# A change to a kernel

A Trainium2 kernel in raw Bass. Each change is traced through the code before it is run; then its result is given, and at the end why.

## The inputs

From the reference program:

~~~python
kernel_name = 'mk_gnn_ffn_d4_gnn_r16_f6a6ba'
~~~

The reference program's inputs, by name, type and shape:

~~~text
x: float32 [3125, 256]
src: int32 [50000]
dst: int32 [50000]
edge_weight: float32 [50000]
L0_ffn_Wg: float32 [256, 8]
L0_ffn_bg: float32 [8]
L0_ffn_bias: float32 [8]
L0_ffn_W1: float32 [8, 256, 512]
L0_ffn_b1: float32 [8, 512]
L0_ffn_W2: float32 [8, 512, 256]
L0_ffn_b2: float32 [8, 256]
L1_gnn_W1: float32 [256, 256]
L1_gnn_att_src1: float32 [1, 4, 64]
L1_gnn_att_dst1: float32 [1, 4, 64]
L1_gnn_b1: float32 [256]
L1_gnn_W2: float32 [256, 256]
L1_gnn_att_src2: float32 [1, 4, 64]
L1_gnn_att_dst2: float32 [1, 4, 64]
L1_gnn_b2: float32 [256]
L1_ffn_router_w: float32 [8, 256]
L1_ffn_w1: float32 [8, 256, 256]
L1_ffn_b1: float32 [8, 256]
L1_ffn_w2: float32 [8, 256, 256]
L1_ffn_b2: float32 [8, 256]
L2_gnn_W: float32 [256, 256]
L2_gnn_b: float32 [256]
L2_gnn_W1: float32 [256, 256]
L2_gnn_b1: float32 [256]
L2_gnn_W2: float32 [256, 256]
L2_gnn_b2: float32 [256]
L2_ffn_W_gat: float32 [256, 16]
L2_ffn_att_src: float32 [4, 4]
L2_ffn_att_dst: float32 [4, 4]
L2_ffn_b_gat: float32 [16]
L2_ffn_ln_gamma: float32 [16]
L2_ffn_ln_beta: float32 [16]
L2_ffn_W1: float32 [4, 256, 512]
L2_ffn_b1: float32 [4, 512]
L2_ffn_W2: float32 [4, 512, 256]
L2_ffn_b2: float32 [4, 256]
L2_ffn_edge_index: int32 [2, 65536]
L3_gnn_W1_l: float32 [256, 256]
L3_gnn_b1: float32 [256]
L3_gnn_W1_r: float32 [256, 256]
L3_gnn_W2_l: float32 [256, 256]
L3_gnn_b2: float32 [256]
L3_gnn_W2_r: float32 [256, 256]
L3_ffn_Wg: float32 [256, 8]
L3_ffn_bg: float32 [8]
L3_ffn_W1: float32 [8, 256, 1024]
L3_ffn_b1: float32 [8, 1024]
L3_ffn_W2: float32 [8, 1024, 256]
L3_ffn_b2: float32 [8, 256]
~~~

## The kernel

This version passes the check below. Parts that the changes do not touch are left out, as marked.

~~~python
import concourse.bass as bass
from concourse import mybir
from collections import namedtuple
from contextlib import ExitStack
F32 = mybir.dt.float32
F16 = mybir.dt.float16
I32 = mybir.dt.int32
U32 = mybir.dt.uint32
U16 = mybir.dt.uint16
ALU = mybir.AluOpType
ACT = mybir.ActivationFunctionType
AX = mybir.AxisListType.X
# ... lines 13 to 17 left out
P = 128
N = 3125
D = 256
KD = D // P
NT = -(-N // P)
NPAD = NT * P
# ... lines 24 to 26 left out
HEADS = 4
# ... lines 28 to 30 left out
GB = 4
# ... lines 32 to 34 left out
RING = 48
GUARD = 60.0
TT = 2 * P
EMAX = 8
# ... lines 39 to 52 left out
def program(nc, a, out):
    LA = Edges("by_src", 50000, 167, 2, False)
    LB = Edges("by_dst", 50000, 0, 0, False)
    LF = Edges("by_ffn_dst", 65536, 96, 1, True)
    TMAX = LF.tiles
    whole = ExitStack()
    with whole:
        scopes = [0]
        spent = []
        def scope(ctx):
# ... lines 63 to 68 left out
            def sb(name, shape, dt=F32):
                return ctx.enter_context(nc.sbuf_tensor(f"{name}_{n}", shape, dt))
            def pb(name, shape, dt=F32):
                return ctx.enter_context(nc.psum_tensor(f"{name}_{n}", shape, dt))
            def sem(name):
                s = nc.alloc_semaphore(f"{name}_{n}")
                ctx.callback(spent.append, s)
                return s
            return sb, pb, sem
        sb, _, sem = scope(whole)
        passed = sem("passed")
        def hold(eng, sem, value):
            eng.wait_ge(sem, value)
            eng.sem_inc(passed, 1)
        def linker(eng, sem, base=0):
# ... lines 84 to 92 left out
        X = sb("X", [P, NT + 1, D])
        ident = sb("ident", [P, P])
        iota_row = sb("iota_row", [P, P])
        before = sb("before", [P, P])
# ... lines 97 to 99 left out
        list_dram = {e.name: nc.dram_tensor(f"list_{e.name}", [e.rows, e.width], F32, kind="Internal").ap()
# ... lines 101 to 110 left out
        W1TAB = D + 1
        WGAT = D + HEADS
        WF = 16 + HEADS
        tab1 = [nc.dram_tensor(f"table_ones{i}", [NPAD, W1TAB], F32, kind="Internal").ap() for i in range(3)]
        tabg = [nc.dram_tensor(f"table_gat{i}", [NPAD, WGAT], F32, kind="Internal").ap() for i in range(2)]
        tabx = nc.dram_tensor("table_gcn", [NPAD, D], F32, kind="Internal").ap()
        tabf = nc.dram_tensor("table_ffn_gat", [NPAD, WF], F32, kind="Internal").ap()
        XD = nc.dram_tensor("rows_by_token", [NPAD, D], F32, kind="Internal").ap()
        YD = nc.dram_tensor("out_by_choice", [2 * NPAD + RT * TT, D], F32, kind="Internal").ap()
        kept = sb("kept", [P, EMAX, NT])
        XN = sb("XN", [P, NT, WGAT + HEADS])
# ... lines 122 to 131 left out
        wgt = {n: sb(f"w_{n}", [P, KD, w]) for n, w in shapes.items()}
        row = {n: sb(f"row_{n}", [P, w]) for n, w in (("gat2", D), ("gcn2", D), ("sage1", D), ("sage2", D), ("gatf", 16), ("gamma", 16), ("beta", 16),
# ... lines 134 to 175 left out
        def rank_scope(sb, pb, sem, e, psR, psT, psn, spare=None):
# ... lines 177 to 223 left out
            link(nc.vector.tensor_scalar(run[:, 0, :], v["psT"][0:NT, 0:C], 1.0 / MEMBER, None, ALU.mult))
# ... lines 225 to 286 left out
                m = nc.tensor.matmul(v["psT"][0:NT, 0:C], v["column"][:, b, :], v["mask"][:, b, :], start=(b == 0), stop=(b == NT - 1))
# ... lines 288 to 327 left out
        def join_quarters(link, e, room, bits, got, there, with_ids):
# ... lines 329 to 331 left out
            T = slice(0, e.tiles)
# ... lines 333 to 381 left out
        def unpack(link, e, room, pieces, HV, extra=None, with_ids=None):
# ... lines 383 to 385 left out
            T = slice(0, e.tiles)
# ... lines 387 to 398 left out
        def setup():
            with ExitStack() as ctx:
                sb, pb, sem = scope(ctx)
# ... lines 402 to 449 left out
                with nc.Block() as block:
# ... lines 451 to 486 left out
                    def _(pool):
                        tail = 50000 - whole_rows * LA.cols
                        nc.gpsimd.memset(key[LA.name][:, tail:], NT * P + P * 7).then_inc(pads, 1)
                        nc.gpsimd.memset(key[LB.name][:, tail:], NT * P + P * 7).then_inc(pads, 1)
# ... lines 491 to 502 left out
                        nc.gpsimd.memset(X[:, NT - 1:NT + 1, :].rearrange("p t d -> p (t d)"), 0.0).then_inc(own, 1)
                        nc.gpsimd.memset(eps[:, :], LN_EPS).then_inc(own, 1)
                        nc.gpsimd.memset(kept[:, :, :], 1.0).then_inc(own, 1)
                        pool.wait_ge(own, 3)
                        nc.gpsimd.memset(kept[:, :, 0:1], 0.0).then_inc(own, 1)
# ... lines 508 to 529 left out
                    def _(dve):
# ... lines 531 to 539 left out
                        for n, (e, dst) in enumerate(((LA, la), (LB, slot_of[LB.name]))):
                            def payload():
# ... lines 542 to 545 left out
                                if e is LA:
                                    link(nc.vector.tensor_copy(rec[:, :, 0], v["tk"][:, 0:BYP]))
                                    quarter_payload(link, v, ewi, parts)
                                    dve.sem_inc(split, 1)
# ... lines 550 to 559 left out
                            dve.sem_inc(spread, 1)
# ... lines 561 to 580 left out
                        join_quarters(link, LA, free[0], bits, [psV[:, k, 0:LA.tiles] for k in range(4)], there, lambda: dve.sem_inc(planed, 1))
# ... lines 582 to 584 left out
                        dve.sem_inc(ids_apart, 1)
# ... lines 586 to 588 left out
                    def _(act):
# ... lines 590 to 601 left out
                        for t in range(NT):
                            nc.scalar.activation(XN[:, t, 0:D], X[:, t, :], ACT.Copy, accum_out=total[:, t:t + 1]).then_inc(totalled, 1)
                        act.wait_ge(totalled, NT)
                        nc.scalar.activation(lower[:, :], total[:, :], ACT.Copy, scale=-1.0 / D).then_inc(lowered, 1)
                        act.wait_ge(lowered, 1)
                        for t in range(NT):
                            nc.scalar.activation(XN[:, t, 0:D], X[:, t, :], ACT.Identity, bias=lower[:, t:t + 1]).then_inc(centred, 1)
                        for t in range(NT):
# ... lines 610 to 612 left out
                            nc.scalar.activation(square[:, t % 2, :], XN[:, t, 0:D], ACT.Square, accum_out=squares[:, t:t + 1]).then_inc(squared, 1)
                        act.wait_ge(squared, NT)
                        nc.scalar.activation(sd[:, :], squares[:, :], ACT.Sqrt, bias=eps[:, 0:1], scale=1.0 / D).then_inc(rooted, 1)
                        act.wait_ge(scaling, 1)
                        for t in range(NT):
                            nc.scalar.activation(XN[:, t, 0:D], XN[:, t, 0:D], ACT.Copy, scale=rstd[:, t:t + 1]).then_inc(normed, 1)
# ... lines 619 to 655 left out
                        ids_by_tile(LA, apart, sel, psB).then_inc(ids_there, 1)
        setup()
        def by_tile(dram):
            return dram.rearrange("(t p) w -> p t w", p=P)
# ... lines 660 to 666 stand in the diff
                sb, pb, sem = scope(ctx)
                st, mv = sb("st", [P, 2, TG, 6]), sb("mv", [P, 2, TG, 2])
                sd, rstd = sb("sd", [P, 2, TG]), sb("rstd", [P, 2, TG])
# ... lines 670 to 676 stand in the diff
                    psL = pb("psL", [P, RL, 512])
                if small is not None:
                    sW, sn, sout, sbias = small
                    HALF = 13
                    psG = pb("psG", [P, 2, 512])
                folded = first is not None and first.hid is not None
                bias_out, bias_ready = sem("bias_out"), sem("bias_ready")
                if first is not None:
                    ats = sb("ats", [P, 4, KD, P])
                    psA = pb("psA", [P, 2, 512])
                    psY = pb("psY", [P, 2, 512])
                    if first.hid is not None:
                        hts = sb("hts", [P, 4, KD, P])
                        psH = pb("psH", [P, 4, P])
                if got is not None:
                    RING = 8
# ... lines 693 to 702 left out
                turned, copied, multd, kept = sem("turned"), sem("copied"), sem("multd"), sem("kept")
# ... lines 704 to 708 left out
                with nc.Block() as block:
                    if got is not None:
                        @block.sync
                        def _(sp):
# ... lines 713 to 716 left out
                            sp.wait_ge(stored, 16 * len(groups) * len(tables))
                    elif tables:
                        @block.sync
                        def _(sp):
                            for dram, src, w, when in tables:
                                for g, (t0, t1) in enumerate(groups):
                                    if when == "kept":
                                        sp.wait_ge(kept, t1)
                                    elif when == "small":
                                        sp.wait_ge(kept, 2)
# ... lines 727 to 729 left out
                            sp.wait_ge(stored, 16 * len(groups) * len(tables))
# ... lines 731 to 736 left out
                    def _(pe):
# ... lines 738 to 753 left out
                        def give(t):
# ... lines 755 to 762 left out
                            for k in range(KD):
                                m = nc.tensor.matmul(psY[:, t % 2, 0:D], src[:, t % 4, k, :], first.W[:, k, 0:D],
                                                     start=(k == 0), stop=(k == KD - 1))
                            m.then_inc(given, 1)
                        def turn_b(t):
                            pe.wait_ge(xs_ready, group_of[t] + 1)
                            if t >= RB:
                                pe.wait_ge(copied, t - RB + 1)
                            for k in range(KD):
                                m = nc.tensor.transpose(psT[:, t % RB, k * P:(k + 1) * P], rows(t)[:, k * P:(k + 1) * P], ident[:, :])
                            m.then_inc(turned, 1)
                        def mult_b(t):
                            pe.wait_ge(copied, t + 1)
                            if W is not None:
# ... lines 777 to 788 stand in the diff
                            for h in range(KD):
                                for k in range(KD):
                                    m = nc.tensor.matmul(psH[:, h, 0:1], first.hid[0][:, k, h * P:(h + 1) * P], first.col[:, k:k + 1],
                                                         start=(k == 0), stop=(k == KD - 1))
                            m.then_inc(bias_out, 1)
# ... lines 794 to 807 left out
                    def _(act):
# ... lines 809 to 812 left out
                        def copy_a(t):
# ... lines 814 to 816 left out
                            if first.col is None or folded:
                                nc.scalar.copy(ats[:, t % 4, :, :].rearrange("p k n -> p (k n)"), psA[:, t % 2, 0:D]).then_inc(copied_a, 1)
                            else:
                                for k in range(KD):
# ... lines 821 to 823 left out
                        def fire(t):
# ... lines 825 to 827 left out
                            if t >= 4:
                                act.wait_ge(given, t - 3)
                            for k in range(KD):
                                m = nc.scalar.activation(hts[:, t % 4, k, :], psH[:, k, :], ACT.Relu, bias=first.hid[1][:, k:k + 1])
# ... lines 832 to 854 stand in the diff
                        if ln and first is None:
                            root(0)
                        def store(g):
                            t0, t1 = groups[g]
                            for dram, src, w, when in tables:
                                if when == "kept":
                                    act.wait_ge(kept, t1)
# ... lines 862 to 881 left out
                        if att is not None:
                            act.wait_ge(scored, 1)
                            nc.scalar.activation(att.own[:, :, :], zo[:, :, :], ACT.Exp).then_inc(powered, 1)
                    @block.vector
                    def _(dve):
                        link = linker(dve, chain)
                        def widen(g):
                            t0, t1 = groups[g]
                            av = first.group(t0, t1)
                            nc.vector.tensor_tensor(av, av, first.scale[:, t0:t1].unsqueeze(2).to_broadcast([P, t1 - t0, D]), ALU.mult).then_inc(a_ready, 1)
# ... lines 892 to 909 left out
                        if degrees is not None:
                            link(nc.vector.tensor_scalar(deg[:, :], degrees, 0.0, None, ALU.is_gt))
                            nc.vector.tensor_scalar(safe[:, :], degrees, 2e-35, None, ALU.max).then_inc(safe_ready, 1)
                        if folded:
                            dve.wait_ge(bias_out, 1)
                            nc.vector.tensor_tensor(first.hid[1][:, :], first.hid[1][:, :], psH[:, 0:KD, 0], ALU.add).then_inc(bias_ready, 1)
                        if first is not None:
                            widen(0)
                        for g, (t0, t1) in enumerate(groups):
# ... lines 919 to 927 left out
                            if got is not None:
                                for t in range(t0, t1):
# ... lines 930 to 932 left out
                                    nc.vector.scalar_tensor_tensor(out=X[:, t, :], in0=land[:, t % RING, 1, :], scalar=GW[:, t, 1:2],
                                                                   in1=X[:, t, :], op0=ALU.mult, op1=ALU.add).then_inc(combined, 1)
# ... lines 935 to 953 left out
                        if small is not None:
                            dve.wait_ge(multd, NT)
                            for h in range(2):
# ... lines 957 to 965 left out
                                m.then_inc(kept, 1)
                            dve.wait_ge(kept, 2)
                        if att is not None:
                            if small is None:
                                dve.wait_ge(kept, NT)
                            c0 = width * att.c
# ... lines 972 to 980 left out
                            nc.vector.tensor_tensor(zo[:, :, :], zo[:, :, :], att.AD[:, :, HEADS:2 * HEADS], ALU.subtract).then_inc(scored, 1)
        def edge_sum(name, e, table, W, acc, begin, AD, c, each=None):
            with ExitStack() as ctx:
                sb, pb, sem = scope(ctx)
# ... lines 985 to 1003 left out
                with nc.Block() as block:
                    @block.scalar
                    def _(act):
                        def take_ids(i, k0):
# ... lines 1008 to 1013 left out
                            nc.scalar.copy(ids[:, k0 % DEEP, :], src).then_inc(ids_ready, 1)
                        def keep_turned(i, k0):
                            act.wait_ge(turned_s, k0 + 1 if i is None else i * DEEP + (k0 + 1))
                            nc.scalar.copy(St[:, k0 % GB, :, :].rearrange("p j n -> p (j n)"), psS[:, k0 % 2, :]).then_inc(turned_c, 1)
# ... lines 1018 to 1043 left out
                    def _(pool):
                        def gather(g):
                            for j in range(EG):
                                pool.indirect_dma_start(G[:, g, j, :], None, table,
                                                        bass.IndirectOffsetOnAxis(ids[:, g, j:j + 1], 0)).then_inc(gathered[g], 16)
# ... lines 1049 to 1055 left out
                    def _(pe):
# ... lines 1057 to 1069 left out
                        pe.sem_inc(summed, FREE)
                        pe.wait_ge(cleared, 1)
                        for j in range(EG):
                            nc.tensor.matmul(psM[:, j, 0:W], S[:, GB - 1, j, :], G[:, DEEP - 1, j, :], start=True, stop=True).then_inc(summed, 1)
# ... lines 1074 to 1079 left out
                        with pe.Fori(0, trips) as i:
                            for g in range(DEEP):
# ... lines 1082 to 1087 left out
                                for j in range(EG):
                                    pe.wait_ge(added, i * TRIP + (g * EG + j + 1 + EG))
                                    nc.tensor.matmul(psM[:, j, 0:W], S[:, g % GB, j, :], G[:, g, j, :], start=True, stop=True).then_inc(summed, 1)
                                fetch(i, g + 2, bl[g % GB * EG:(g % GB + 1) * EG])
                    @block.vector
                    def _(dve):
# ... lines 1094 to 1098 left out
                        def add_up(i, n0, b):
# ... lines 1100 to 1102 left out
                            nc.vector.tensor_tensor(ab, ab, psM[:, n0 % EG, 0:W], ALU.add).then_inc(added, 1)
# ... lines 1104 to 1119 left out
                        begin().then_inc(added, EG)
                        score(None, 0)
                        with dve.Fori(0, trips) as i:
                            for g in range(DEEP):
                                if g % GB == 0:
# ... lines 1125 to 1127 left out
                                    if each is not None:
                                        each(i * 2 + g // GB)
# ... lines 1130 to 1137 left out
                                for j in range(EG):
                                    make_s(i, g + AHEAD, j)
                        _, bl = nc.values_load_multi_w_load_instructions(
                            blk[e.name][0:1, e.tiles:e.tiles + EG], engines=[DVE], min_val=0, max_val=NT - 1,
# ... lines 1142 to 1148 stand in the diff
                sb, pb, sem = scope(ctx)
                ID, DL, WT = planes[e.name]
                ids = sb("ids", [P, GB, EG], I32)
                G = sb("G", [P, RING, W])
                S = sb("S", [P, GB, EG, P])
                psM = pb("psM", [P, EG, 512])
                flat = G[:, :, :].rearrange("p s w -> p (s w)")
                if job is not None:
                    HV = -(-job.e.tiles // 512)
                    HW = job.e.tiles // HV
# ... lines 1159 to 1165 left out
                    room = flat[:, 0:4 * job.e.tiles]
                    by_tile_too = job.e is not LF
                    if by_tile_too:
                        c0 = 4 * job.e.tiles
                        sel = flat[0:QUARTER, c0:c0 + 4 * job.e.whole].rearrange("p (c t) -> p c t", c=4)
                        c0 += 4 * job.e.whole
                        apart = flat[0:QUARTER, c0:c0 + 4 * P].rearrange("p (c n) -> p c n", c=4)
                ids_ready, s_ready = sem("ids_ready"), sem("s_ready")
                placed_p, placed_t, scaled, moved = sem("placed_p"), sem("placed_t"), sem("scaled"), sem("moved")
                sorted_all, unpacked = sem("sorted_all"), sem("unpacked")
                planed, turned_ids, ids_apart, ids_there = sem("planed"), sem("turned_ids"), sem("ids_apart"), sem("ids_there")
# ... lines 1177 to 1182 stand in the diff
                        sp.sem_inc(landed, GB)
                        if job is not None and job.extra is not None:
                            sp.dma_start(extra[:, :, :], job.extra.rearrange("(p t) r -> p t r", p=P)).then_inc(back, 16)
                            sp.wait_ge(back, 16)
                        with sp.Fori(0, TILES // GB) as i:
                            for g in range(GB):
                                sp.wait_ge(gathered[g], i * (16 * EG) + 16 * EG)
                                sp.sem_inc(landed, 1)
                        for k in range(TILES // GB * GB, TILES):
                            sp.wait_ge(gathered[k % GB], (k // GB + 1) * (16 * EG))
                            sp.sem_inc(landed, 1)
                    @block.scalar
                    def _(act):
                        def take_ids(i, k0):
# ... lines 1197 to 1199 left out
                            else:
                                act.wait_ge(summed, i * U + (k0 * EG + EG))
                                act.wait_ge(landed, i * GB + (k0 + 1))
                                src = tile_ids[e.name][:, bass.ds(i * U + k0 * EG, EG)]
                            nc.scalar.copy(ids[:, k0 % GB, :], src).then_inc(ids_ready, 1)
                        def pieces(n, ring):
                            act.wait_ge(placed_p, n + 1)
                            for k in range(2):
                                m = nc.scalar.activation(Pk[:, ring, k, :], Pp[:, ring, :], ACT.Copy, scale=job.piece(k, n))
                            m.then_inc(scaled, 1)
                        act.wait_ge(cleared, 1)
                        for k in range(AHEAD):
                            take_ids(None, k)
# ... lines 1213 to 1224 stand in the diff
                                    for j in range(EG):
                                        pieces(i * U + (g * EG + EG + j), (g + 1) % 2 * EG + j)
                    @block.gpsimd
                    def _(pool):
                        def gather(k):
                            for j in range(EG):
                                pool.indirect_dma_start(G[:, k % RG * EG + j, :], None, table,
                                                        bass.IndirectOffsetOnAxis(ids[:, k % GB, j:j + 1], 0)).then_inc(gathered[k % GB], 16)
                        with pool.Fori(0, TILES // RG) as i:
                            for k in range(RG):
                                hold(pool, ids_ready, i * RG + (k + 1))
# ... lines 1236 to 1240 left out
                    def _(pe):
# ... lines 1242 to 1254 left out
                        def products(i, g, at, due):
                            pe.wait_ge(s_ready, i * GB + (g + 1))
                            pe.wait_ge(landed, due[g])
                            for j in range(EG):
# ... lines 1259 to 1261 left out
                                if job is not None:
                                    carry(i * U + (g * EG + j), g % 2 * EG + j)
                        pe.sem_inc(summed, FREE)
                        pe.wait_ge(cleared, 1)
                        if job is not None:
                            bracket(True)
                        for j in range(EG):
                            nc.tensor.matmul(psM[:, j, 0:W], S[:, GB - 1, j, :], G[:, (GB - 1) * EG + j, :], start=True, stop=True).then_inc(summed, 1)
                        with pe.Fori(0, PAIRS) as i:
                            _, at = nc.values_load_multi_w_load_instructions(
                                slot[e.name][0:1, bass.ds(i * U, U)], engines=[PE], min_val=0, max_val=RING - 1,
                                skip_runtime_bounds_check_because="a tile's number modulo the ring")
# ... lines 1274 to 1279 stand in the diff
                            bracket(False).then_inc(sorted_all, 1)
                            if by_tile_too:
                                pe.wait_ge(planed, 1)
                                turn_ids(job.e, psM[:, 0, :]).then_inc(turned_ids, 1)
                                pe.wait_ge(ids_apart, 1)
                                ids_by_tile(job.e, apart, sel, psM[:, 1, :]).then_inc(ids_there, 1)
                    @block.vector
                    def _(dve):
                        def make_s(i, k0, j):
                            t = slice(k0 * EG + j, k0 * EG + j + 1) if i is None else bass.ds(i * U + (k0 * EG + j), 1)
# ... lines 1290 to 1295 left out
                        def place(n, ring):
                            nc.vector.tensor_scalar(Pp[:, ring, :], iota16[:, 0:P], job.pos(n), None, ALU.is_equal).then_inc(placed_p, 1)
                            nc.vector.tensor_scalar(Ot[:, ring, :], iota16[:, 0:job.e.tiles], job.tile(n), None, ALU.is_equal).then_inc(placed_t, 1)
                        def add_up(i, n0, b):
# ... lines 1300 to 1302 left out
                            nc.vector.tensor_tensor(ab, ab, psM[:, n0 % EG, 0:W], ALU.add).then_inc(added, 1)
# ... lines 1304 to 1310 left out
                        begun = begin()
                        if begun is None:
                            dve.sem_inc(added, EG)
                        else:
                            begun.then_inc(added, EG)
                        if job is not None:
# ... lines 1317 to 1329 stand in the diff
                                    if job is not None:
                                        dve.wait_ge(moved, i * U + (g * EG + j + 1))
                                        place(i * U + (g * EG + EG + j), (g + 1) % 2 * EG + j)
                        _, bl = nc.values_load_multi_w_load_instructions(
                            blk[e.name][0:1, e.tiles:e.tiles + EG], engines=[DVE], min_val=0, max_val=NT - 1,
# ... lines 1335 to 1337 left out
                        if job is not None:
# ... lines 1339 to 1343 left out
                            unpack(link, job.e, room, [psV[:, k, :, 0:HW] for k in range(2)], HV, None if extra is None else extra[:, :, 0],
                                   (lambda: dve.sem_inc(planed, 1)) if by_tile_too else None)
                            if by_tile_too:
# ... lines 1347 to 1349 left out
                                dve.sem_inc(ids_apart, 1)
                                dve.wait_ge(ids_there, 1)
                                link(nc.vector.tensor_copy(tile_ids[job.e.name][:, 0:job.e.whole], psM[:, 1, 0:job.e.whole]))
        def route(E, ranks_lf=False, early=None, keep_rows=False):
            with ExitStack() as ctx:
                sb, pb, sem = scope(ctx)
# ... lines 1356 to 1387 left out
                if ranks_lf:
# ... lines 1389 to 1391 left out
                    ranked = rank_scope(sb, pb, sem, LF, [psR[:, r, :] for r in range(2)], psN, psC,
# ... lines 1393 to 1396 left out
                with nc.Block() as block:
# ... lines 1398 to 1491 left out
                    def _(act):
# ... lines 1493 to 1496 left out
                        for c in range(2):
                            act.wait_ge(tiled, c + 1)
                            nc.scalar.activation(token[:, c, :, 1, :], in_tile[:, c, :, :], ACT.Copy, scale=choice_lo[:, c:c + 1]).then_inc(low_set, 1)
# ... lines 1500 to 1524 left out
        def experts(name, E, Hd, func, w1, b1, w2, b2, sorts=False, resid=False):
            nh = Hd // P
            T = routed_tiles(E)
# ... lines 1528 to 1531 left out
            with ExitStack() as ctx:
                sb, pb, sem = scope(ctx)
# ... lines 1534 to 1537 left out
                small, held1_in, held2_in = sem("small"), sem("held1_in"), sem("held2_in")
# ... lines 1539 to 1562 left out
                psT = pb("psT", [P, 2, KD, TT])
# ... lines 1564 to 1580 left out
                with nc.Block() as block:
# ... lines 1582 to 1609 left out
                    def _(pool):
# ... lines 1611 to 1621 left out
                        each = LF.by_pool // T
# ... lines 1623 to 1754 left out
        def combine_out():
            RING = 8
            with ExitStack() as ctx:
                sb, _, sem = scope(ctx)
                got = sb("got", [P, RING, 2, D])
# ... lines 1760 to 1762 left out
                with nc.Block() as block:
                    @block.sync
                    def _(sp):
                        for t in range(NT):
                            if t >= RING:
                                sp.wait_ge(done, t - RING + 1)
                            sp.dma_start(got[:, t % RING, :, :], choices[:, t, :, :]).then_inc(there[t % RING], 16)
                    @block.vector
                    def _(dve):
                        link = linker(dve, chain)
                        for t in range(NT):
# ... lines 1774 to 1776 left out
                            nc.vector.scalar_tensor_tensor(out=X[:, t, :], in0=got[:, t % RING, 1, :], scalar=GW[:, t, 1:2],
                                                           in1=X[:, t, :], op0=ALU.mult, op1=ALU.add).then_inc(done, 1)
                    @block.scalar
                    def _(act):
                        full = NT - 1
                        for t0 in range(0, full, 4):
                            act.wait_ge(done, t0 + 4)
                            act.dma_start(out[t0 * P:(t0 + 4) * P, :].rearrange("(t p) d -> p t d", p=P), X[:, t0:t0 + 4, :]).then_inc(stored, 16)
                        act.wait_ge(done, NT)
                        act.dma_start(out[full * P:N, :], X[0:LAST, full, :]).then_inc(stored, 16)
# ... lines 1787 to 1789 left out
        def xn_row(t):
            return XN[:, t, 0:D]
        def tile_of(v, i):
            return v[:, bass.ds(i, 1), :].rearrange("p a d -> p (a d)")
        def add_to(v, w):
            return nc.vector.tensor_tensor(v, v, w, ALU.add)
        def zeros_in(acc, W):
            return lambda: nc.vector.memset(acc[:, :, 0:W], 0.0)
        def self_terms(TB, own, acc, c):
            def begin():
# ... lines 1800 to 1810 left out
        with ExitStack() as ctx:
            sb, pb, sem = scope(ctx)
            acc = XN
# ... lines 1814 to 1822 left out
        with ExitStack() as ctx:
            sb, pb, sem = scope(ctx)
            acc = sb("acc", [P, NT, WGAT])
# ... lines 1826 to 1829 left out
            def fold(link):
# ... lines 1831 to 1856 left out
            att = Att(XN, AD, own, 64)
            dense("gat1", SHORT_END, acc_row, got=True, fold=fold, W=(wgt["gat1"], WGAT + HEADS), into=table_row,
                  tables=[(tabg[0], XN, WGAT, "kept")], att=att)
            edge_sum("gat1", LB, tabg[0], WGAT, acc, self_terms(XN, own, acc, 64), AD, 64)
            dense("gat2", FIVES, acc_row, ln=False, fold=denominators, front=divided, col=column["gat1"], W=(wgt["gat2"], WGAT + HEADS),
                  into=table_row, tables=[(tabg[1], XN, WGAT, "kept")], att=att)
            edge_sum("gat2", LB, tabg[1], WGAT, acc, self_terms(XN, own, acc, 64), AD, 64,
                     each=lambda i: add_to(tile_of(X, i), row["gat2"][:, :]))
            dense("ffn1", FIVES, xn_row, fold=denominators, front=divided_into_x, small=(wgt["gate1"], 8, LG, []), tables=[(XD, XN, D, "rows")])
        experts("ffn1", 8, 256, ACT.Gelu, a["L1_ffn_w1"], a["L1_ffn_b1"], a["L1_ffn_w2"], a["L1_ffn_b2"], resid=True)
        with ExitStack() as ctx:
            sb, pb, sem = scope(ctx)
            acc = sb("acc", [P, NT, WF])
            TF = sb("TF", [P, NT, WF + HEADS])
# ... lines 1871 to 1874 left out
            tile_sum("gcn", LA, tabx, D, XN, lambda: None,
                     job=Job(LF, LF.by_pool, list_dram[LF.name][0:LF.slots, :]), each=lambda i: add_to(tile_of(X, i), row["gcn2"][:, :]))
            def to_x(t, ps):
                return nc.vector.tensor_tensor(X[:, t, :], X[:, t, :], ps, ALU.add)
            dense("gatf", FIVES, xn_row, first=First(xn_row, acc_group, DINV, column["gcn"], (wgt["gcn1"], column["gcn1"]), wgt["gcn2"], to_x, None),
                  small=(wgt["gatf"], WF + HEADS, TF, []), att=Att(TF, AD, own, 4), tables=[(XD, XN, D, "rows"), (tabf, TF, WF, "small")])
            edge_sum("gatf", LF, tabf, WF, acc, self_terms(TF, own, acc, 4), AD, 4)
            with ExitStack() as c3:
# ... lines 1883 to 1885 left out
                with nc.Block() as block:
                    @block.vector
                    def _(dve):
# ... lines 1889 to 1905 left out
                        link(nc.vector.tensor_tensor(s16, s16, row["gamma"][:, :].unsqueeze(1).to_broadcast(full), ALU.mult))
                        link(nc.vector.tensor_tensor(s16, s16, row["beta"][:, :].unsqueeze(1).to_broadcast(full), ALU.add))
# ... lines 1908 to 1910 left out
                    def _(act):
                        act.wait_ge(var_ready, 1)
                        nc.scalar.activation(var[:, :, :], var[:, :, :], ACT.Sqrt, bias=eps[:, 0:1], scale=1 / 16).then_inc(rooted, 1)
        sort_ffn_ctx.close()
        experts("ffn2", 4, 512, ACT.Gelu, a["L2_ffn_W1"], a["L2_ffn_b1"], a["L2_ffn_W2"], a["L2_ffn_b2"])
# ... lines 1916 to 1933 stand in the diff
                    return nc.vector.memset(acc[:, :, 0:W], 0.0)
                return begin
            def joined(link, t0, t1):
                for t in range(t0, t1):
                    m = nc.vector.scalar_tensor_tensor(out=XN[:, t, 0:D], in0=acc[:, t, 0:D], scalar=rdeg[:, t:t + 1], in1=TR[:, t, :],
                                                       op0=ALU.mult, op1=ALU.add)
                link(m)
                return nc.vector.tensor_scalar(XN[:, t0:t1, 0:D], XN[:, t0:t1, 0:D], 0.0, None, ALU.max)
            def joined_into_x(link, t0, t1):
                for t in range(t0, t1):
# ... lines 1944 to 1954 stand in the diff
def kernel(**inputs):
    import numpy as _np
    import concourse.bacc as _bacc
    from concourse.bass_utils import run_bass_kernel_spmd as _run
# ... lines 1959 to 1968 left out
~~~

## The check

Each version is built for the chip and then run in the instruction-level simulator with its race detector on. The run must end, and the outputs must be finite and agree with the reference within bounds. A version can fail by a data race, a semaphore race, a deadlock, NaN or inf, wrong values, a read of memory that it has not written, or a refusal by the build. The simulator fills memory that was never written with NaN and refuses most reads of bytes that still belong to an earlier tile.

## Change 1, to the kernel above

~~~diff
--- before.py
+++ after.py
@@ -660,7 +660,7 @@
         FIVES = [(t, t + TG) for t in range(0, NT, TG)]
         SHORT_END = [(0, 5), (5, 10), (10, 15), (15, 20), (20, 23), (23, 25)]
         def dense(name, groups, rows, ln=True, got=None, front=None, first=None, col=None, W=None, scale=None, into=None,
-                  small=None, tables=(), att=None, fold=None, degrees=None, also=None):
+                  small=None, tables=(), att=None, fold=None, degrees=None, hold=None):
             LAG = 9 if first is not None else 0
             width = HEADS
             with ExitStack() as ctx:
@@ -670,7 +670,8 @@
                 turns = W is not None or small is not None
                 if turns:
                     RB = 1 if first is not None and first.hid is not None else 2
-                    xts = sb("xts", [P, 4, KD, P])
+                    xts = sb("xts", [P, 4, KD, P]) if hold is None else hold
+                    XTS = 4 if hold is None else NT
                     psT = pb("psT", [P, RB, 512])
                 if W is not None:
                     RL = 3 if first is None else 2
@@ -777,12 +778,12 @@
                                 if t >= RL:
                                     pe.wait_ge(kept, t - RL + 1)
                                 for k in range(KD):
-                                    m = nc.tensor.matmul(psL[:, t % RL, 0:W[1]], xts[:, t % 4, k, :], W[0][:, k, 0:W[1]],
+                                    m = nc.tensor.matmul(psL[:, t % RL, 0:W[1]], xts[:, t % XTS, k, :], W[0][:, k, 0:W[1]],
                                                          start=(k == 0), stop=(k == KD - 1))
                             if small is not None:
                                 c0 = t % HALF * sn
                                 for k in range(KD):
-                                    m = nc.tensor.matmul(psG[:, t // HALF, c0:c0 + sn], xts[:, t % 4, k, :], sW[:, k, 0:sn],
+                                    m = nc.tensor.matmul(psG[:, t // HALF, c0:c0 + sn], xts[:, t % XTS, k, :], sW[:, k, 0:sn],
                                                          start=(k == 0), stop=(k == KD - 1))
                             m.then_inc(multd, 1)
                         if folded:
@@ -832,23 +833,19 @@
                             m.then_inc(fired, 1)
                         def copy_b(t):
                             act.wait_ge(turned, t + 1)
-                            if t >= 4:
-                                act.wait_ge(multd, t - 3)
+                            if t >= XTS:
+                                act.wait_ge(multd, t - XTS + 1)
                             if col is None:
-                                nc.scalar.copy(xts[:, t % 4, :, :].rearrange("p k n -> p (k n)"), psT[:, t % RB, 0:D]).then_inc(copied, 1)
+                                nc.scalar.copy(xts[:, t % XTS, :, :].rearrange("p k n -> p (k n)"), psT[:, t % RB, 0:D]).then_inc(copied, 1)
                             else:
                                 for k in range(KD):
-                                    m = nc.scalar.activation(xts[:, t % 4, k, :], psT[:, t % RB, k * P:(k + 1) * P], ACT.Relu,
+                                    m = nc.scalar.activation(xts[:, t % XTS, k, :], psT[:, t % RB, k * P:(k + 1) * P], ACT.Relu,
                                                              bias=col[:, k:k + 1])
                                 m.then_inc(copied, 1)
                         def keep(t):
                             act.wait_ge(multd, t + 1)
-                            if also is not None:
-                                nc.scalar.copy(into(t), psL[:, t % RL, 0:D])
-                                nc.scalar.copy(also(t), psL[:, t % RL, D:2 * D]).then_inc(kept, 1)
-                            else:
-                                nc.scalar.activation(into(t), psL[:, t % RL, 0:W[1]], ACT.Copy,
-                                                     scale=1.0 if scale is None else scale[:, t:t + 1]).then_inc(kept, 1)
+                            nc.scalar.activation(into(t), psL[:, t % RL, 0:W[1]], ACT.Copy,
+                                                 scale=1.0 if scale is None else scale[:, t:t + 1]).then_inc(kept, 1)
                         if degrees is not None:
                             act.wait_ge(safe_ready, 1)
                             nc.scalar.activation(safe[:, :], safe[:, :], ACT.Sqrt).then_inc(rooted, 1)
@@ -1142,7 +1139,7 @@
                             skip_runtime_bounds_check_because="the chip clamps the block to the last one")
                         for j in range(EG):
                             add_up(None, e.tiles + j, bl[j])
-        def tile_sum(name, e, table, W, acc, begin, job=None, each=None):
+        def tile_sum(name, e, table, W, acc, begin, job=None, each=None, later=None):
             PAIRS, TILES = e.tiles // U, e.whole // EG
             RG = RING // EG
             with ExitStack() as ctx:
@@ -1177,6 +1174,11 @@
                 gathered = [sem(f"gathered{g}") for g in range(GB)]
                 summed, added, cleared, landed = sem("summed"), sem("added"), sem("cleared"), sem("landed")
                 FREE = (GB - 1) * EG
+                if later is not None:
+                    rows_t, w_own = later
+                    psO = pb("psO", [P, 512])
+                    own_t = sb("own_t", [P, KD, P])
+                    own_copied, own_given, own_taken = sem("own_copied"), sem("own_given"), sem("own_taken")
                 with nc.Block() as block:
                     @block.sync
                     def _(sp):
@@ -1213,12 +1215,23 @@
                         if job is not None:
                             for j in range(EG):
                                 pieces(j, j)
+                        def own_tile(n):
+                            nc.scalar.copy(own_t[:, :, :], (rows_t[:, n, :, :] if isinstance(n, int) else rows_t[:, n, :, :].rearrange("p t k n -> p (t k) n"))).then_inc(own_copied, 1)
+                        if later is not None:
+                            own_tile(0)
                         with act.Fori(0, TILES // GB) as i:
                             for g in range(GB):
                                 take_ids(i, g + AHEAD)
+                                if g == 1 and later is not None:
+                                    act.wait_ge(own_given, i + 1)
+                                    own_tile(bass.ds(i + 1, 1))
                                 if job is not None:
                                     for j in range(EG):
                                         pieces(i * U + (g * EG + EG + j), (g + 1) % 2 * EG + j)
+                        if later is not None:
+                            for n in range(TILES // GB + 1, PAIRS):
+                                act.wait_ge(own_given, n)
+                                own_tile(n)
                         if job is not None:
                             with act.Fori(TILES // GB, PAIRS) as i:
                                 for g in range(GB):
@@ -1274,6 +1287,13 @@
                             _, due = nc.values_load_multi_w_load_instructions(
                                 groups_due[e.name][0:1, bass.ds(i * GB, GB)], engines=[PE], min_val=GB + 1, max_val=GB + TILES,
                                 skip_runtime_bounds_check_because="at least one group, at most all of them")
+                            if later is not None:
+                                pe.wait_ge(own_copied, i + 1)
+                                pe.wait_ge(own_taken, i + 1)
+                                for k in range(KD):
+                                    m = nc.tensor.matmul(psO[:, 0:D], own_t[:, k, :], w_own[:, k, :],
+                                                         start=(k == 0), stop=(k == KD - 1))
+                                m.then_inc(own_given, 1)
                             for g in range(GB):
                                 products(i, g, at, due)
                         if job is not None:
@@ -1317,13 +1337,18 @@
                             for j in range(EG):
                                 place(j, j)
                             dve.sem_inc(moved, EG)
+                        if later is not None:
+                            dve.sem_inc(own_taken, 1)
                         with dve.Fori(0, PAIRS) as i:
                             _, bl = nc.values_load_multi_w_load_instructions(
                                 blk[e.name][0:1, bass.ds(i * U, U)], engines=[DVE], min_val=0, max_val=NT - 1,
                                 skip_runtime_bounds_check_because="the chip clamps the block to the last one")
-                            if each is not None:
+                            if each is not None and later is None:
                                 each(i)
                             for g in range(GB):
+                                if g == 2 and later is not None:
+                                    dve.wait_ge(own_given, i + 1)
+                                    each(i, psO[:, 0:D]).then_inc(own_taken, 1)
                                 for j in range(EG):
                                     add_up(i, g * EG + j, bl[g * EG + j])
                                     make_s(i, g + AHEAD, j)
@@ -1916,18 +1941,17 @@
         with ExitStack() as ctx:
             sb, pb, sem = scope(ctx)
             TR = sb("TR", [P, NT + 1, D])
+            turned_rows = TR[:, :, :].rearrange("p t (k n) -> p t k n", k=KD)
             acc = XN
             rdeg = sb("rdeg", [P, NT])
             def in_degrees(link):
                 link(nc.vector.tensor_scalar(rdeg[:, :], acc[:, :, D], 1.0, None, ALU.max))
                 link(nc.vector.reciprocal(rdeg[:, :], rdeg[:, :]))
-            def own_row(t):
-                return TR[:, t, :]
-            def add_biases(i):
-                add_to(tile_of(TR, i), row["sage1"][:, :])
-                return add_to(tile_of(X, i), row["sage2"][:, :])
-            def add_own(i):
-                return add_to(tile_of(X, i), tile_of(TR, i))
+            def own_and_biases(i, product):
+                add_to(tile_of(X, i), row["sage2"][:, :])
+                return nc.vector.tensor_tensor(tile_of(TR, i), product, row["sage1"][:, :], ALU.add)
+            def own_into_x(i, product):
+                return add_to(tile_of(X, i), product)
             def zeros_beside(acc, W):
                 def begin():
                     nc.vector.memset(TR[:, NT, :], 0.0)
@@ -1944,11 +1968,13 @@
                     m = nc.vector.scalar_tensor_tensor(out=X[:, t, :], in0=acc[:, t, 0:D], scalar=rdeg[:, t:t + 1], in1=X[:, t, :],
                                                        op0=ALU.mult, op1=ALU.add)
                 return m
-            dense("sage1", SHORT_END, xn_row, got=True, W=(wgt["sage1"], 2 * D), into=own_row, also=xn_row, tables=[(tab1[1], XN, D, "kept")])
-            tile_sum("sage1", LB, tab1[1], W1TAB, acc, zeros_beside(acc, W1TAB), each=add_biases)
+            dense("sage1", SHORT_END, xn_row, got=True, W=(wgt["sage1"][:, :, D:2 * D], D), into=xn_row, hold=turned_rows, tables=[(tab1[1], XN, D, "kept")])
+            tile_sum("sage1", LB, tab1[1], W1TAB, acc, zeros_beside(acc, W1TAB), each=own_and_biases,
+                     later=(turned_rows, wgt["sage1"][:, :, 0:D]))
             dense("sage2", FIVES, xn_row, ln=False, fold=in_degrees, front=joined,
-                  W=(wgt["sage2"], 2 * D), into=own_row, also=xn_row, tables=[(tab1[2], XN, D, "kept")])
-            tile_sum("sage2", LB, tab1[2], W1TAB, acc, zeros_in(acc, W1TAB), each=add_own)
+                  W=(wgt["sage2"][:, :, D:2 * D], D), into=xn_row, hold=turned_rows, tables=[(tab1[2], XN, D, "kept")])
+            tile_sum("sage2", LB, tab1[2], W1TAB, acc, zeros_in(acc, W1TAB), each=own_into_x,
+                     later=(turned_rows, wgt["sage2"][:, :, 0:D]))
             dense("ffn3", FIVES, xn_row, fold=in_degrees, front=joined_into_x, small=(wgt["gate3"], 8, LG, [row["gate3"][:, :]]), tables=[(XD, XN, D, "rows")])
         experts("ffn3", 8, 1024, ACT.Gelu, a["L3_ffn_W1"], a["L3_ffn_b1"], a["L3_ffn_W2"], a["L3_ffn_b2"])
         combine_out()
~~~

### Trace

1. The hunks in order.
 - `dense` signature: `also` goes, `hold=None` comes.
 - `xts` may be `hold`; `XTS` is 4 or NT.
 - `mult_b`: indexes `t % XTS`.
 - `copy_b`: wait and index use `XTS`. `keep`: only the one-activation form remains.
 - `tile_sum` signature: `later`.
 - Allocations: `psO` (one PSUM bank), `own_t` (1 KiB per partition), semaphores `own_copied`, `own_given`, `own_taken`.
 - ACT: `own_tile` before, inside and after its loop.
 - PE: KD matmuls into `psO` per trip.
 - DVE: initial `own_taken`, and `each(i, psO)` at g == 2.
 - Tail: `turned_rows` views TR; new `each` functions; sage calls take weight halves.

2. Trip counts. `Edges("by_dst", 50000, 0, 0, False)` has its sizes left out. 50000/128 gives 391 tiles; with 24 possible block boundaries that is 415 slots. X and TR both have NT + 1 = 26 tiles, and the unchanged `each(i)` indexes X by the trip, so up to 26 trips fit (16 slots each if EG = 4). With 392 whole tiles TILES = 98 and TILES // GB = 24. These are inferred numbers; the argument is tried with PAIRS = 26.

3. `own_tile` coverage. The prologue copies tile 0. ACT trips i = 0..23 copy tile i + 1, that is 1..24. The tail `range(TILES // GB + 1, PAIRS)` = range(25, 26) copies tile 25. That makes 26 increments of `own_copied`, and PE waits for i + 1 up to 26. The counts match, and the formula leaves no gap or overlap for any TILES // GB below PAIRS.

4. Does tile 25 hold written bytes? `dense` with `hold` writes `xts[:, t % 25]` for t = 0..24 only. In sage1 `zeros_beside` runs `nc.vector.memset(TR[:, NT, :], 0.0)` in `begin()`. ACT's `own_tile(25)` follows `own_given` >= 25, whose matmuls waited for `own_taken` >= 2 and more, which the DVE raises on `each(0)`, queued behind that memset. The Trainium skill calls the VectorE queue strict FIFO, and an engine-attached increment fires on completion. So the memset comes first. In sage2 tile 25 still holds sage1's finite `product + row`. Written in both cases.

5. TR overwritten by `own_and_biases` while still a source? At trip i DVE waits `own_given` >= i + 1, hence PE read `own_t` after `own_copied` i + 1, hence ACT finished reading TR tile i. DVE then writes tile i. ACT concurrently may read tile i + 1, a different 1 KiB. No overlap.

6. `own_t` has one buffer. `own_tile(i + 1)` follows `act.wait_ge(own_given, i + 1)`, attached to the last matmul of trip i. PE matmuls complete in program order, so both reads are over. `psO` has one bank: PE's trip i waits `own_taken` >= i + 1, the initial 1 plus i reads by `each`. The attached instruction is in both functions the one that reads `product`. The reuse closes.

7. Semaphore ambiguity: can `own_given` pass a value before both waiters see it? Increment i + 2 needs `own_copied` i + 2, behind ACT's wait for i + 1, and `own_taken` i + 2, behind DVE's wait for i + 1. `own_taken` comes from DVE only, and its second increment depends on PE having passed the first. Ordered.

8. Deadlock. PE trip i start needs `own_copied` i + 1 from ACT trip i − 1 at g == 1, and `own_taken` i + 1 from DVE trip i − 1 at g == 2.
 - ACT there has taken ids for groups up to 4(i−1) + 1 + AHEAD, whose `summed` wait is (i−1)·U + (1+AHEAD)·EG + EG. With `summed` started at FREE = 12 plus 4 dummies and AHEAD = 2 (its line is left out), that is 16 + 16(i−1), met once trip i − 2's products ended. With AHEAD = 3 it needs one group of trip i − 1, which PE runs after its own matmul i − 1. Neither waits on PE trip i.
 - DVE at g == 2 of trip i − 1 needs `own_given` i, issued at the head of PE's trip i − 1.
 - For PE to reach the head of trip i it finishes group 4i − 1, whose bank is freed by adds in DVE trip i − 1, past its own wait. `make_s` runs AHEAD groups in front.
 - First trip: `own_tile(0)`, `own_taken` = 1, so PE starts. Last: ACT's tail waits 25, given at PE trip 24. DVE at trip 25 waits 26. No cycle.

9. `dense` with `hold`. `copy_b` no longer waits for `multd` since t never reaches 25; every tile has its own slot, so no reuse exists. In sage2 `front=joined` reads TR tiles t0..t1 on DVE; can ACT's `copy_b(t)` overwrite one early? `copy_b` waits `turned` t + 1, PE's `turn_b` waits `xs_ready` of t's group, and `joined` links `m` before the final max. Groups are disjoint tiles, so later groups' TR rows are untouched. Closed for the printed lines.

10. `keep`: `into=xn_row` writes XN[:, t, 0:256] after `multd` t + 1, with scale 1.0 and W[1] = 256. PE has already transposed that row by then. The store's `kept` still rises once per tile. No wait was lost with the removed branch.

11. Values. Earlier columns 0:D went to TR and D:2D to XN. Now D:2D goes to XN and `w_own` is 0:D, applied to the same transposed rows with k chunks in the same layout ((k n) of 256). sage1's TR gets product + sage1 bias and X gets the sage2 bias; sage2's X gets the product. `joined` and `joined_into_x` then add the neighbour means. Same sums, float32.

12. Build. `psO` holds 256 floats in one bank; the sage calls have no job, so PSUM holds EG banks plus one. DVE reads one PSUM input and one SBUF input, legal by the Trainium skill's PSUM page. The parameter `hold` shadows the helper `hold(eng, sem, value)` inside `dense`; the printed lines of `dense` never call the helper, and left-out ones cannot be judged. SBUF growth is 1 KiB in `tile_sum`, while `dense` drops 4 KiB.

13. No fault follows. The riskiest new access is DVE's overwrite of TR tile i, still the transposed source until shortly before; `dve.wait_ge(own_given, i + 1)` closes it. The residual doubt lies in left-out lines, the shadowed name and space. The forecast is a pass.

Verdict before the run: it passes the check (chance of passing: 84 in 100).

### Result

The version passed the check.

## Why change 1 passed

A near version deadlocked:

~~~text
DeadlockException: Deadlock detected!
simulate(): machine quiescent with 5 timeline(s) still parked — deadlock:
  The program has branches, so an instruction said to be still to come may never run.
  Core 0: PE is stuck at I-20817 (EventSemaphore, just before kernel.py:1283): own_copied_28 (Sem204) is 0 and must be >= 1. Nothing found on this core adds to it under that name.
  Core 0: ACT is stuck at I-20487 (RegisterAlu, just before kernel.py:1206): summed_28 (Sem200) is 16 and must be >= 20. PE I-20833 (Matmult, kernel.py:1262) would add 1, but comes 7 instructions after I-20817, where PE is stuck; 15 more instructions would add to it.
[cut]
~~~

From that version to this one:

~~~diff
--- before.py
+++ after.py
@@ -1216,10 +1216,21 @@
                             for j in range(EG):
                                 pieces(j, j)
+                        def own_tile(n):
+                            nc.scalar.copy(own_t[:, :, :], (rows_t[:, n, :, :] if isinstance(n, int) else rows_t[:, n, :, :].rearrange("p t k n -> p (t k) n"))).then_inc(own_copied, 1)
+                        if later is not None:
+                            own_tile(0)
                         with act.Fori(0, TILES // GB) as i:
                             for g in range(GB):
                                 take_ids(i, g + AHEAD)
+                                if g == 1 and later is not None:
+                                    act.wait_ge(own_given, i + 1)
+                                    own_tile(bass.ds(i + 1, 1))
                                 if job is not None:
                                     for j in range(EG):
                                         pieces(i * U + (g * EG + EG + j), (g + 1) % 2 * EG + j)
+                        if later is not None:
+                            for n in range(TILES // GB + 1, PAIRS):
+                                act.wait_ge(own_given, n)
+                                own_tile(n)
                         if job is not None:
                             with act.Fori(TILES // GB, PAIRS) as i:
@@ -1337,5 +1348,5 @@
                             for g in range(GB):
                                 if g == 2 and later is not None:
-                                    dve.wait_ge(own_given, i + 2)
+                                    dve.wait_ge(own_given, i + 1)
                                     each(i, psO[:, 0:D]).then_inc(own_taken, 1)
                                 for j in range(EG):
~~~

The riskiest place is the three-engine handshake around the single buffers `own_t` and `psO`. PE's `pe.wait_ge(own_copied, i + 1)` can be met only by `own_tile` on ACT: tile 0 before the loop, `bass.ds(i + 1, 1)` inside it, the rest in the tail.

The near version has no `own_tile`. Its message says `own_copied_28` is 0, must be >= 1, and nothing found on the core adds to it. PE therefore stops before the first products. ACT stops with `summed_28` at 16 against 20: FREE + EG = 16 gives EG = 4, and the first of the four missing counts would come from matmul I-20833, seven instructions after PE's stop. This rule comes from code and message together: a wait needs an increment that can run before it.

The second difference is DVE's wait. With `own_given >= i + 2`, trip 0 would need PE's trip 1, whose `own_taken >= 2` only DVE's later `each` supplies: likely a cycle by itself, not run separately. Here `dve.wait_ge(own_given, i + 1)` is met by the same trip's matmul. It also keeps DVE's write of TR tile i behind ACT's copy of it, while `pe.wait_ge(own_taken, i + 1)` protects `psO`, and `act.wait_ge(own_given, i + 1)` protects `own_t`.

On a chip. No chip run of this version is shown, and a pass in the simulator leaves that open.

The trace in hindsight. The forecast was right. Step 8 decided it, with steps 3, 5 and 6 supplying the counts and the buffer reuse. Recounted for 26 trips: one copy, 24 in the loop and one in the tail give 26 increments of `own_copied`; `own_taken` starts at 1, so trip i needs i earlier reads. The message confirms EG = 4, which step 2 assumed. Steps 2 and 8 rested on left-out sizes and on AHEAD; step 9 on left-out `dense` lines, step 12 on those and the left-out space total. The pass settles for the simulator that the space suffices and that the parameter `hold` shadowing the helper does no harm in `dense`.

To carry over. When a change adds a per-trip handshake between engines over one buffer, find the increment for every wait and check, at the first and last trips, that it can run before that wait without needing a later trip of the waiter.
